# mLSTM cross-attention with decay gates, then a block-quantised gated feed-forward layer

A Trainium2 kernel in raw Bass, and a series of changes to it. Each change is traced through the code, then its result is given.

The kernel runs one raw program per engine, ordered only by semaphores, over eight batches of two 128-row chunks. A first pass normalises `x`, transposes it and the context into `qTa` and `kTa`, accumulates the gates, and starts to round the feed-forward weights block by block through `wraw`, `wy`, `wm` and `wq`. A second pass builds decay matrices in `psB` and scores in `psA`, multiplies them into `DC`, sums the heads back into `psA` and adds the carried state with `inter`, while the remaining weight units go through the same rounding. A last pass runs the gate, up and down products on tiles. A `Stage` turns a step number into a semaphore count, and a `Chain` makes an engine wait for its own earlier instruction.

## The inputs

The reference program's inputs, by name, type and shape:

~~~text
x: float32 [8, 256, 512]
ctx_2048: float32 [8, 256, 512]
L0_xattn_Wi: float32 [1536, 16]
L0_xattn_bi: float32 [16]
L0_xattn_Wf: float32 [1536, 16]
L0_xattn_bf: float32 [16]
L0_xattn_ln_scale: float32 [512]
L0_ffn_w_gate: float32 [2048, 512]
L0_ffn_w_up: float32 [2048, 512]
L0_ffn_w_down: float32 [512, 2048]
~~~

## The kernel

This version passes the check below. Parts that the changes do not touch are left out, as marked.

~~~python
import concourse.bass as bass
from concourse import mybir
from contextlib import ExitStack
F32 = mybir.dt.float32
BF16 = mybir.dt.bfloat16
I32 = mybir.dt.int32
FP8 = mybir.dt.float8e4
ALU = mybir.AluOpType
ACT = mybir.ActivationFunctionType
AX = mybir.AxisListType
P = 128
B, S, E = 8, 256, 512
NH, DH = 16, 32
HC = E // P
HPC = P // DH
NCH = S // P
INNER = 2048
IC = INNER // P
TILES = B * NCH
MXB = 32
VW = DH + 1
SPLIT = 3
DROW = 32
DCN = 6
GK = 2 * NH
UN = 1024
UB = UN // MXB
XB = NCH * E // MXB
LN_EPS = 1e-5
EPS = 1e-6
NEG = -1e30
D_MAX = 1e18
EXPO = 0x7F800000
W_UNIT = 2.0 ** -4
INV_W = float(252 << 23)
W_SLOPE = 2.0 ** 22 * 0.8125
W_BASE = 2.0 ** 23 * 0.5625 * W_UNIT
W_LOW = -6.0 * W_UNIT
W_HIGH = (2.0 ** 23 * 2.1875 + 6.0) * W_UNIT
INV_A = float((254 - 4) << 23)
ACT_MAX = 7.5 * 2.0 ** -6
W_OUT = 1.0 / (4.0 * W_UNIT)
A_OUT = 16.0
PW = 1024
PC = PW // E
PK = PW // P
PB = PW // MXB
DVE_PRE, DVE_LINKS, FFN_LINKS, POOL_PRE, POOL_LINKS = 4, 17, 6, 2, 6
class Stage:
    def __init__(self, sem, per):
        self.sem, self.per = sem, per
    def at(self, step, k):
        return step * self.per + k + 1
    def two_back(self, step, k):
        first = isinstance(step, int) and step == 0
        return self.at(step, max(k - 1, 0) if first else k - 1)
    def unit(self, w):
        return self.at(w, 1)
    def unit_before(self, w, n):
        return self.at(0, 0) if isinstance(w, int) and w < n else self.at(w, 1 - n)
class Chain:
    def __init__(self, eng, sem, per):
        self.eng, self.sem, self.per = eng, sem, per
        self.base = self.k = self.before = 0
    def link(self, ins):
        self.tag(ins)
        self.wait()
    def tag(self, ins):
        self.k += 1
        ins.then_inc(self.sem, 1)
    def wait(self):
        self.eng.wait_ge(self.sem, self.base + self.k)
    def enter(self, rounds):
        if self.k:
            self.before, self.k = self.k, 0
        self.base = rounds * self.per + self.before
    def again(self):
        assert self.k == self.per, self.k
        self.k = 0
    def leave(self, rounds):
        self.base, self.k = self.before + rounds * self.per, 0
def kernel_body(nc, x, ctx_in, wi, bi, wf, bf, ln_scale, w_gate, w_up, w_down,
# ... lines 83 to 92 left out
    with ExitStack() as st:
        def sb(name, shape, dt=F32):
            return st.enter_context(nc.sbuf_tensor(name, shape, dt))
        def sem(name):
            return st.enter_context(nc.semaphore(name))
        def stage(name, per=1):
            stages.append(Stage(sem(name), per))
            return stages[-1]
        x1_dram = nc.dram_tensor("x1_scratch", [TILES, P, E], F32, kind="Internal").ap()
        gs_dram = nc.dram_tensor("gate_split_scratch", [2 * SPLIT, P, S], BF16, kind="Internal").ap()
        g5_dram = nc.dram_tensor("gate_carry_scratch", [P, P], F32, kind="Internal").ap()
# ... lines 104 to 118 left out
        def early_part(i):
            return early[:, i * NCH * E:(i + 1) * NCH * E].rearrange("p (c e) -> p c e", c=NCH)
# ... lines 121 to 141 left out
        DC = [sb(f"DC{n}", [P, HC * P]) for n in range(DCN)]
# ... lines 143 to 176 left out
        def spent(i):
            return kTa[:, i, :, :].rearrange("p a b -> p (a b)")
# ... lines 179 to 189 left out
        psA = st.enter_context(nc.psum_tensor("psA", [P, HPC, 512], F32))
        psB = [st.enter_context(nc.psum_tensor(f"psB{i}", [P, 512], F32)) for i in range(2)]
        psC = [st.enter_context(nc.psum_tensor(f"psC{i}", [P, 512], F32)) for i in range(2)]
# ... lines 193 to 229 left out
        pow_ready = stage("pow_ready")
        m_ready = stage("m_ready")
        wn_ready = stage("wn_ready")
        wq_ready = stage("wq_ready")
        wT_mm = stage("wT_mm")
        wT_ev = stage("wT_ev")
        d_ld = sem("d_ld")
        g5b_ld = sem("g5b_ld")
        ctc_ld = sem("ctc_ld")
        xr_ld = sem("xr_ld")
        v_mm = stage("v_mm", 2)
        vp_ready = stage("vp_ready", 2)
        vw_ready = stage("vw_ready")
# ... lines 243 to 280 left out
        block = st.enter_context(nc.Block())
        def blocks(ap):
            return ap.rearrange("p (a b) -> p a b", b=MXB)
        def spread(ap, n, width=MXB):
            return ap.unsqueeze(2).broadcast_to([P, n, width])
        def settle(eng):
            eng.sem_inc(waits_carried, 1)
        def pipeline(chain, eng, step):
            step(0, 0, 0, True, False)
            with eng.Fori(0, B // 2 - 1) as i:
                for q in range(2):
                    if chain and q == 0:
                        chain.enter(i)
                    step(2 * i + q + 1, 1 - q, i + q, False, False)
                if chain:
                    chain.again()
            if chain:
                chain.leave(B // 2 - 1)
            step(B - 1, 1, B // 2 - 1, False, True)
# ... lines 300 to 313 left out
        def after(p, n):
            return 1 - p, n + p
        @block.sync
        def _(sp):
# ... lines 318 to 320 left out
            for s in out_st:
                sp.sem_inc(s, 16)
            def load_x(b, p):
                sp.dma_start(xt[p], x_v[b]).then_inc(x_ld[p], 16)
            def load_c(b, p):
                sp.dma_start(ct[p], ctx_v[b]).then_inc(c_ld[p], 16)
            def load_w(src, p, parts):
                dst = wraw[p][:, :].rearrange("p (t h) -> p t h", t=parts)
                sp.dma_start(dst, src).then_inc(w_ld[p], 16)
            load_x(0, 0)
            load_c(0, 0)
            load_w(wd_v[0], 0, HC)
            for k in range(2):
                sp.dma_start(wgt[:, :, NH * k:NH * (k + 1)], (wi_v, wf_v)[k]).then_inc(const_ld, 16)
                sp.dma_start(brow[0:1, NH * k:NH * (k + 1)],
                             (bi, bf)[k].rearrange("(a n) -> a n", a=1)).then_inc(const_ld, 16)
            load_x(1, 1)
            load_c(1, 1)
            load_w(wd_v[1], 1, HC)
            sp.dma_start(lns[:, :], ln_scale.rearrange("(a n) -> a n", a=1).broadcast_to([P, E])).then_inc(const_ld, 16)
            def pre_turn(b, p, n):
                sp.wait_ge(tr_done.sem, tr_done.at(b, 1))
                settle(sp)
                load_x(b + 2, p)
                sp.wait_ge(tr_done.sem, tr_done.at(b, 2))
                settle(sp)
                load_c(b + 2, p)
                sp.wait_ge(y_ready.sem, y_ready.unit(b))
                settle(sp)
                load_w(wd_v[b + 2], p, HC)
# ... lines 351 to 353 left out
            def load_gate(b):
                load_w(wg_v[b], 0, 2)
            def load_up(b):
                load_w(wu_v[b], 1, 2)
            def load_ctc(b):
                sp.dma_start(ctc[:, :], ctx_v[b][:, 0, :]).then_inc(ctc_ld, 16)
            def load_xr(b):
                sp.dma_start(xr, x_v[b]).then_inc(xr_ld, 16)
            def load_decay(b, p):
                rows = bass.ts(b, NH)
                for c in range(NCH):
                    r = DROW * (2 * p + c)
                    t = slice(c * P, (c + 1) * P)
                    sp.dma_start(movt[r:r + SPLIT, :, :].rearrange("s j (i t) -> s (j i) t", t=P),
                                 gs_dram[0:SPLIT, rows, t]).then_inc(d_ld, 16)
                    for s in range(SPLIT):
                        k = r + SPLIT + HC * s
                        sp.dma_start(statt[k:k + HC, :, :],
                                     gs_dram[SPLIT + s, rows, t].rearrange("(j i) t -> i j t", i=HC)).then_inc(d_ld, 16)
            def load_carry(b):
                for j in range(HPC):
                    src = g5_dram[bass.ts(HPC * b + j, HC), :].rearrange("i t -> (i t)").unsqueeze(0)
                    sp.dma_start(g5b[DH * j:DH * (j + 1), :, :].rearrange("p i t -> p (i t)"),
                                 src.broadcast_to([DH, HC * P])).then_inc(g5b_ld, 16)
            sp.wait_ge(y_ready.sem, y_ready.unit(B - 2))
            load_gate(0)
            sp.wait_ge(y_ready.sem, y_ready.unit(B - 1))
            load_up(0)
            load_ctc(0)
            sp.wait_ge(y_ready.sem, y_ready.unit(B))
            load_gate(1)
            sp.wait_ge(split_ready, 1)
            sp.dma_start(gs_dram.rearrange("s p t -> p s t"), spl[:, :, :]).then_inc(gs_st, 16)
            sp.wait_ge(g5_ready, 1)
            sp.dma_start(g5_dram, g5).then_inc(g5_st, 16)
# ... lines 389 to 393 left out
            load_carry(0)
            sp.wait_ge(y_ready.sem, y_ready.unit(B + 1))
            load_up(1)
            sp.wait_ge(tr_done.sem, tr_done.at(B - 1, 2))
            load_xr(0)
            def store_x1(b):
                sp.wait_ge(x1_ready.sem, x1_ready.at(b, 1))
                settle(sp)
                sp.dma_start(x1_dram[bass.ts(b, NCH)].rearrange("c p e -> p c e"), x1).then_inc(x1_st, 16)
            def turn(b, p, first, weights):
# ... lines 404 to 412 left out
                if weights:
                    sp.wait_ge(y_ready.sem, y_ready.unit(2 * b + B + 2))
                    settle(sp)
                    load_gate(b + 2)
# ... lines 417 to 419 left out
                if weights:
                    sp.wait_ge(y_ready.sem, y_ready.unit(2 * b + B + 3))
                    settle(sp)
                    load_up(b + 2)
# ... lines 424 to 434 left out
            def load_x1(t, p):
                sp.dma_start(x1r[p], x1_dram[t]).then_inc(x1_ld[p], 16)
# ... lines 437 to 450 left out
        def _(gp):
            nc.gpsimd.memset(ident[:, :], 0.0).then_inc(pool_init, 1)
            nc.gpsimd.memset(mhalf[:, :], -0.5)
            gp.wait_ge(pool_init, 1)
            nc.gpsimd.affine_select(out=ident[:, :], in_=ident[:, :], compare_op=ALU.not_equal, fill=1.0,
                                    base=0, pattern=[[-1, P]], channel_multiplier=1).then_inc(pool_init, 1)
            gp.wait_ge(pool_init, 2)
            nc.gpsimd.tensor_copy(identb[:, :], ident[:, :]).then_inc(pool_init, 1)
            ch = Chain(gp, pool_pre_step, 2 * POOL_PRE)
            def rsqrt(chain, dst, src, tmp, mean, negmean, bias):
                settle(gp)
                nc.gpsimd.tensor_scalar(negmean, mean, -1.0, 0.0, ALU.mult, ALU.add)
                chain.link(nc.gpsimd.tensor_scalar(tmp, src, 1.0, LN_EPS, ALU.mult, ALU.add))
                chain.link(nc.gpsimd.tensor_tensor(dst, tmp, mhalf[:, 0:NCH], ALU.pow))
                return nc.gpsimd.tensor_tensor(bias, negmean, dst, ALU.mult)
            def w_back(w, p):
                gp.wait_ge(wn_ready.sem, wn_ready.unit(w))
                settle(gp)
                nc.gpsimd.tensor_tensor(blocks(wq[p][:, :]), blocks(wq[p][:, :]), spread(ws4[p][:, :], UB),
                                        ALU.mult).then_inc(wq_ready.sem, 1)
            def x_rsqrt(b):
                gp.wait_ge(mv_ready.sem, mv_ready.at(b, 1))
                gp.wait_ge(qn_ready.sem, qn_ready.at(b, 0))
                rsqrt(ch, rs1[:, :], mv[:, :, 1], rt1[:, :], mv[:, :, 0], nm1[:, :],
                      nb1[:, :]).then_inc(rs_ready.sem, 1)
            def tables():
                gp.wait_ge(dve_init, 1)
                nc.gpsimd.affine_select(out=mask[:, :], in_=mask[:, :], compare_op=ALU.is_ge, fill=NEG,
                                        base=0, pattern=[[1, P]],
                                        channel_multiplier=-1).then_inc(tables_ready, 1)
                done = 0
                for slot in range(2 * NCH):
                    for s in range(SPLIT):
                        if done:
                            gp.wait_ge(hot_step, done)
                        nc.gpsimd.affine_select(out=hot[:, :], in_=hot[:, :], compare_op=ALU.not_equal, fill=1.0,
                                                base=-(DROW * slot + SPLIT + HC * s), pattern=[[-1, HC]],
                                                channel_multiplier=1).then_inc(hot_step, 1)
                        done += 1
                nc.gpsimd.tensor_tensor(cen[:, :], cen[:, :], ident[:, :], ALU.add).then_inc(pool_init, 1)
            def gate_weights():
                gp.wait_ge(const_ld, 16 * 5)
                nc.gpsimd.tensor_tensor(wgt[:, HC:2 * HC, :], wgt[:, HC:2 * HC, :], wgt[:, 2 * HC:3 * HC, :],
                                        ALU.add).then_inc(wgt_ready, 1)
            def pre_step(b, p, n, first, last):
                if not last:
                    x_rsqrt(b + 1)
                if not first:
                    w_back(b - 1, 1 - p)
            x_rsqrt(0)
            tables()
            gate_weights()
            pipeline(ch, gp, pre_step)
            ch = Chain(gp, pool_step, 2 * POOL_LINKS)
            def head_rsqrt(b):
                var, guess, half, root = (sm[:, k] for k in (3, 4, 2, 0))
                gp.wait_ge(he_ready.sem, he_ready.at(b, 1))
                ch.link(nc.gpsimd.tensor_tensor(half, guess, guess, ALU.mult))
                ch.link(nc.gpsimd.tensor_tensor(half, half, var, ALU.mult))
                settle(gp)
                ch.link(nc.gpsimd.tensor_scalar(half, half, -0.5, 1.5, ALU.mult, ALU.add))
                nc.gpsimd.tensor_tensor(root, guess, half, ALU.mult).then_inc(hr_ready.sem, 1)
            def residual(b):
                hn = sq.rearrange("p c h d -> p c (h d)")
                gp.wait_ge(hn_ready.sem, hn_ready.at(b, 1))
                ch.link(nc.gpsimd.tensor_tensor(hn, hn, lns[:, :].unsqueeze(1).broadcast_to([P, NCH, E]), ALU.mult))
                gp.wait_ge(xr_ld, 16 * b + 16)
                gp.wait_ge(x1_st, 16 * b + 16)
                gp.wait_ge(xn_ready.sem, xn_ready.at(b, 0))
                settle(gp)
                nc.gpsimd.tensor_tensor(x1, hn, xr, ALU.add).then_inc(x1_ready.sem, 1)
            def x1_rsqrt(b):
                gp.wait_ge(mv2_ready.sem, mv2_ready.at(b, 1))
                gp.wait_ge(xn_ready.sem, xn_ready.at(b, 0))
                rsqrt(ch, rs2[:, :], mv2[:, :, 1], rt2[:, :], mv2[:, :, 0], nm2[:, :],
                      nb2[:, :]).then_inc(rs2_ready.sem, 1)
            def weigh(b, p):
                gp.wait_ge(gT_ev, 1)
                gp.wait_ge(vp_ready.sem, vp_ready.at(b, 1))
                gp.wait_ge(state_mm.sem, state_mm.at(b, 0))
                settle(gp)
                nc.gpsimd.tensor_tensor(vw[:, :, :].rearrange("p (i j) d -> p i j d", j=HPC),
                                        vp[p][:, 0, :, :].rearrange("p (i j) d -> p i j d", j=HPC),
                                        gT[:, NCH, bass.ts(b, NH)].rearrange("p (j i) -> p i j", i=HC).unsqueeze(3)
                                        .broadcast_to([P, HC, HPC, VW]), ALU.mult).then_inc(vw_ready.sem, 1)
            def carry_q(b, p):
                gp.wait_ge(g5b_ld, 16 * HPC * b + 16 * HPC)
                if not (isinstance(b, int) and b < 2):
                    gp.wait_ge(inter_done.sem, inter_done.at(b, -1))
                settle(gp)
                nc.gpsimd.tensor_tensor(qs[p][:, :, :], qTa[:, b, :, P:S], g5b[:, :, :], ALU.mult).then_inc(qs_ready.sem, 1)
            def back_x(b):
                gp.wait_ge(xc_ready.sem, xc_ready.at(b, 1))
                settle(gp)
                nc.gpsimd.tensor_tensor(blocks(xd[:, :]), blocks(xc[:, :]), spread(xs4[:, :], XB),
                                        ALU.mult).then_inc(xq_ready.sem, 1)
            def step(b, p, n, first, last):
                if not first:
                    head_rsqrt(b - 1)
                if not first:
                    residual(b - 1)
                if not last:
                    carry_q(b + 1, 1 - p)
                w_back(2 * b + B + 1, 1)
                if not first:
                    x1_rsqrt(b - 1)
                if not last:
                    w_back(2 * b + B + 2, 0)
                    weigh(b + 1, 1 - p)
                if not first:
                    back_x(b - 1)
            w_back(B - 1, 1)
            weigh(0, 0)
            w_back(B, 0)
            carry_q(0, 0)
            pipeline(ch, gp, step)
            def back_p(t, h):
                gp.wait_ge(q_ready.sem, q_ready.at(t, h + 1))
                gp.wait_ge(pT_mm.sem, pT_mm.two_back(t, h))
                settle(gp)
                nc.gpsimd.tensor_tensor(blocks(pd[h]), blocks(pc[h]),
                                        spread(ps4[h][:, :], PB), ALU.mult).then_inc(pq_ready.sem, 1)
            def add_x1(t, p, n):
                gp.wait_ge(x1_ld[p], 16 * n + 16)
                gp.wait_ge(out_st[p], 16 * n + 16)
                gp.wait_ge(y_ev.sem, y_ev.at(t, 1))
                settle(gp)
                nc.gpsimd.tensor_tensor(yo[p], x1r[p], ya[p], ALU.add).then_inc(y_out.sem, 1)
            head_rsqrt(B - 1)
            residual(B - 1)
# ... lines 581 to 589 left out
                    for h in range(2):
                        back_p(2 * i + 2 + p, h)
                    add_x1(2 * i + 1 + p, 1 - p, i + p)
            add_x1(TILES - 1, 1, TILES // 2 - 1)
        @block.scalar
        def _(act):
            act.preload_act_table_set("natural_log_exp_and_others")
            def x_norm(b, p):
                act.wait_ge(rs_ready.sem, rs_ready.at(b, 1))
                for c in range(NCH):
                    last = nc.scalar.activation(xt[p][:, c, :], xt[p][:, c, :], ACT.Identity, scale=rs1[:, c:c + 1],
                                                bias=nb1[:, c:c + 1])
                last.then_inc(qn_ready.sem, 1)
            def copy_T(b, k):
                act.wait_ge(tr_done.sem, tr_done.at(b, k + 1))
                for c in range(NCH):
                    last = nc.scalar.activation((qTa, kTa)[k][:, b, :, c * P:(c + 1) * P],
                                                psA[:, 2 * k + c, :].rearrange("p (i t) -> p i t", i=HC), ACT.Copy)
                last.then_inc(tr_ev.sem, 1)
            def round_const(w, p):
                act.wait_ge(pow_ready.sem, pow_ready.unit(w))
                nc.scalar.activation(wm[:, :], wm[:, :], ACT.Identity, scale=W_SLOPE,
                                     bias=wbase[:, 0:1]).then_inc(m_ready.sem, 1)
            def evac_gate_up(w, which, b):
                act.wait_ge(wT_mm.sem, wT_mm.unit(w))
                nc.scalar.activation((WgT, WuT)[which][:, :, bass.ts(b, 2 * P)],
                                     psC[1][:, :].bitcast(BF16).rearrange("p (c t) -> p c t", c=HC),
                                     ACT.Copy).then_inc(wT_ev.sem, 1)
            def evac_down(w, b):
                act.wait_ge(wT_mm.sem, wT_mm.unit(w))
                nc.scalar.activation(WdT[:, bass.ts(b, 2), :].rearrange("p a b -> p (a b)"), psC[1][:, :].bitcast(BF16),
                                     ACT.Copy).then_inc(wT_ev.sem, 1)
            def pre_step(b, p, n, first, last):
                if not last:
                    x_norm(b + 1, 1 - p)
                copy_T(b, 0)
                copy_T(b, 1)
                round_const(b, p)
                if not first:
                    evac_down(b - 1, b - 1)
# ... lines 630 to 648 left out
            def copy_v(b, p, c):
                act.wait_ge(v_mm.sem, v_mm.at(b, c + 1))
                if c == 0:
                    act.wait_ge(h_done.sem, h_done.at(b - 1, 0) if not isinstance(b, int) or b else h_done.at(0, 0))
                nc.scalar.activation(vp[p][:, c, :, 0:DH], psC[0][:, :].rearrange("p (h d) -> p h d", d=DH),
                                     ACT.Copy).then_inc(vp_ready.sem, 1)
# ... lines 655 to 666 left out
            def head_power(b):
                act.wait_ge(hv_ready.sem, hv_ready.at(b, 1))
                ch.link(nc.scalar.activation(sm[:, 4], sm[:, 3], ACT.Ln))
                nc.scalar.activation(sm[:, 4], sm[:, 4], ACT.Exp, scale=-0.5).then_inc(he_ready.sem, 1)
            def copy_state(b, p):
                if not (isinstance(b, int) and b < 2):
                    act.wait_ge(inter_done.sem, inter_done.at(b, -1))
                act.wait_ge(state_mm.sem, state_mm.at(b, 1))
                nc.scalar.activation(Sst[p][:, :, :].rearrange("p i d -> p (i d)"), psC[0][:, 0:HC * VW],
                                     ACT.Copy, scale=float(DH) ** -0.5).then_inc(state_ev.sem, 1)
            def exps(b, n):
                act.wait_ge(d_mm.sem, d_mm.at(b, n + 1))
                nc.scalar.activation(DC[n % DCN][:, :], psB[n % 2][:, :], ACT.Exp).then_inc(d_exp.sem, 1)
            def copy_h(b, p, c):
                if c == 0 and not (isinstance(b, int) and b < 2):
                    act.wait_ge(hn_ready.sem, hn_ready.at(b, -1))
                if c == 0:
                    act.wait_ge(h_done.sem, h_done.at(b, HPC))
                else:
                    act.wait_ge(inter_done.sem, inter_done.at(b, 1))
                nc.scalar.activation(hf[p][:, c, :, :].rearrange("p (i j) d -> p j i d", j=HPC),
                                     psA[:, :, 0:HC * VW].rearrange("p j (i d) -> p j i d", d=VW),
                                     ACT.Copy).then_inc(h_ev.sem, 1)
            def square(b, p):
                act.wait_ge(h_ev.sem, h_ev.at(b, 2))
                act.wait_ge(x1_ready.sem, x1_ready.at(b, 0))
                nc.scalar.activation(sq, hf[p][:, :, :, 0:DH], ACT.Square).then_inc(sq_ready.sem, 1)
            def x1_norm(b):
# ... lines 695 to 700 left out
            def evac_xq(b):
                act.wait_ge(xqT_mm.sem, xqT_mm.at(b, 1))
                nc.scalar.activation(spent_b[:, b, 0:NCH * E], psC[1][:, :].bitcast(BF16), ACT.Copy).then_inc(xqT_ev.sem, 1)
# ... lines 704 to 736 left out
            def silu(t, h):
                act.wait_ge(p_ready.sem, p_ready.at(t, h))
                act.wait_ge(gate_done.sem, gate_done.at(t, h + 1))
                nc.scalar.activation(sg, psA[:, 0:PC, :].rearrange("p a b -> p (a b)"), ACT.Silu,
                                     scale=W_OUT * A_OUT).then_inc(silu_done.sem, 1)
            def pT_copy(t, h):
                act.wait_ge(down_done.sem, down_done.two_back(t, h))
                act.wait_ge(pT_mm.sem, pT_mm.at(t, h + 1))
                nc.scalar.activation(pTs[h], psB[h][:, :].bitcast(BF16), ACT.Copy).then_inc(pT_ev.sem, 1)
            def y_copy(t, p):
                act.wait_ge(down_done.sem, down_done.at(t, 2))
                act.wait_ge(y_out.sem, y_out.at(t, 0))
                nc.scalar.activation(ya[p], psC[p][:, :], ACT.Copy,
                                     scale=(W_OUT * A_OUT) ** 2).then_inc(y_ev.sem, 1)
            def tile(t, p):
                for h in range(2):
                    pT_copy(t - 1, h)
                    silu(t, h)
                y_copy(t - 1, p)
# ... lines 756 to 769 left out
        def _(ve):
# ... lines 771 to 785 left out
            def reduce_blocks(src, am):
                return nc.vector.tensor_reduce(am, src, AX.X, ALU.max, apply_absolute_value=True)
            def power(am, s4):
                return nc.vector.tensor_scalar(s4.bitcast(I32), am.bitcast(I32), EXPO, None, ALU.bitwise_and)
            def inverse(s4, inv, magic):
                return nc.vector.tensor_scalar(inv.bitcast(I32), s4.bitcast(I32), -1.0, magic, ALU.mult, ALU.add)
            def w_front(w, p, n):
                ve.wait_ge(w_ld[p], 16 * n + 16)
                ch.link(reduce_blocks(blocks(wraw[p][:, :]), wam[p][:, :]))
                ve.wait_ge(wq_ready.sem, wq_ready.unit_before(w, 2))
                ch.link(power(wam[p][:, :], ws4[p][:, :]))
                ch.link(inverse(ws4[p][:, :], winv[p][:, :], INV_W))
                nc.vector.tensor_tensor(blocks(wy[p][:, :]), blocks(wraw[p][:, :]), spread(winv[p][:, :], UB),
                                        ALU.mult).then_inc(y_ready.sem, 1)
            def w_pow(w, p):
                ve.wait_ge(y_ready.sem, y_ready.unit(w))
                ve.wait_ge(wn_ready.sem, wn_ready.unit_before(w, 1))
                nc.vector.tensor_scalar(wm[:, :].bitcast(I32), wy[p][:, :].bitcast(I32), EXPO, None,
                                        ALU.bitwise_and).then_inc(pow_ready.sem, 1)
            def w_round(w, p):
                ve.wait_ge(m_ready.sem, m_ready.unit(w))
                ch.link(nc.vector.scalar_tensor_tensor(out=wy[p][:, :], in0=wy[p][:, :], scalar=W_LOW, in1=wm[:, :],
                                                       op0=ALU.max, op1=ALU.add))
                ve.wait_ge(wT_mm.sem, wT_mm.unit_before(w, 2))
                nc.vector.scalar_tensor_tensor(out=wq[p][:, :], in0=wy[p][:, :], scalar=W_HIGH, in1=wm[:, :],
                                               op0=ALU.min, op1=ALU.subtract).then_inc(wn_ready.sem, 1)
            def x_stats(b, p, n):
                ve.wait_ge(x_ld[p], 16 * n + 16)
                ve.wait_ge(mv_ready.sem, mv_ready.at(b, 0))
                for c in range(NCH):
                    last = nc.vector.bn_stats(stt[:, c, :], xt[p][:, c, :])
                last.then_inc(st_ready.sem, 1)
                ve.wait_ge(st_ready.sem, st_ready.at(b, 1))
                ve.wait_ge(rs_ready.sem, rs_ready.at(b, 0))
                settle(ve)
                for c in range(NCH):
                    last = nc.vector.bn_aggr(mv[:, c, :], stt[:, c, :])
                last.then_inc(mv_ready.sem, 1)
            def pre_step(b, p, n, first, last):
                if not last:
                    x_stats(b + 1, *after(p, n))
                w_front(b, p, n)
                if not first:
                    w_round(b - 1, 1 - p)
                w_pow(b, p)
            x_stats(0, 0, 0)
            pipeline(ch, ve, pre_step)
            ch = Chain(ve, dve_gate_step, 0)
            ch.k = 2
            w_front(B, 0, B // 2)
            w_round(B - 1, 1)
            w_pow(B, 0)
            w_front(B + 1, 1, B // 2)
            ve.wait_ge(hot_step, 2 * NCH * SPLIT)
            nc.vector.tensor_copy(movt[:, :, :].rearrange("p j (i t) -> p j i t", t=P),
                                  hot[:, :].unsqueeze(1).unsqueeze(3).broadcast_to([P, HPC, HC, P])).then_inc(tables_ready, 1)
            ve.wait_ge(ls_ready, 1)
            ch.link(nc.vector.scalar_tensor_tensor(out=f2[:, :], in0=mn[:, :], scalar=-1.0, in1=ab[:, :],
                                                   op0=ALU.mult, op1=ALU.subtract))
            ch.link(nc.vector.tensor_tensor_scan(fc, ones, f2, 0.0, ALU.mult, ALU.add))
            ch.link(nc.vector.tensor_tensor(ga, ig, fc, ALU.subtract))
# ... lines 847 to 853 left out
            ch.link(nc.vector.tensor_copy(spl[:, 1, :], f2))
            ch.tag(nc.vector.tensor_copy(spl[:, SPLIT + 1, :], fc))
            nc.vector.tensor_tensor(spl[:, 2, :], f2, spl[:, 1, :], ALU.subtract)
            ch.wait()
            nc.vector.tensor_tensor(spl[:, SPLIT + 2, :], fc, spl[:, SPLIT + 1, :],
                                    ALU.subtract).then_inc(split_ready, 1)
            w_round(B, 0)
            w_pow(B + 1, 1)
            ch = Chain(ve, dve_step, 2 * DVE_LINKS)
            def c_mult(b, n):
                ve.wait_ge(qk_done.sem, qk_done.at(b, n + 1))
                ve.wait_ge(d_exp.sem, d_exp.at(b, n + 1))
                nc.vector.scalar_tensor_tensor(out=DC[n % DCN][:, :], in0=psA[:, n % HPC, :], scalar=float(DH) ** -0.5,
                                               in1=DC[n % DCN][:, :], op0=ALU.mult, op1=ALU.mult).then_inc(c_ready.sem, 1)
            def head_var(b, p):
                n = hf[p][:, :, :, DH]
# ... lines 870 to 880 left out
                nc.vector.scalar_tensor_tensor(out=sm[:, 3], in0=sm[:, 2], scalar=1.0 / DH, in1=sm[:, 0],
                                               op0=ALU.mult, op1=ALU.add).then_inc(hv_ready.sem, 1)
            def head_norm(b, p):
                ve.wait_ge(hr_ready.sem, hr_ready.at(b, 1))
                nc.vector.tensor_tensor(sq.rearrange("p c h d -> p (c h) d"),
                                        hf[p][:, :, :, 0:DH].rearrange("p c h d -> p (c h) d"),
                                        spread(sm[:, 0].rearrange("p c h -> p (c h)"), NCH * NH),
                                        ALU.mult).then_inc(hn_ready.sem, 1)
            def x1_stats(b):
                ve.wait_ge(x1_ready.sem, x1_ready.at(b, 1))
# ... lines 891 to 897 left out
            def x1_round(b):
                flat = xn.rearrange("p c e -> p (c e)")
                ve.wait_ge(xn_ready.sem, xn_ready.at(b, 1))
                ch.link(reduce_blocks(blocks(flat), xam[:, :]))
                ve.wait_ge(xq_ready.sem, xq_ready.at(b, 0))
                ch.link(power(xam[:, :], xs4[:, :]))
                ch.link(inverse(xs4[:, :], xinv[:, :], INV_A))
                settle(ve)
                ch.link(nc.vector.tensor_tensor(blocks(x8[:, :]), blocks(flat), spread(xinv[:, :], XB), ALU.mult,
                                                saturate=False))
                ve.wait_ge(xqT_mm.sem, xqT_mm.at(b, 0))
                settle(ve)
                nc.vector.tensor_scalar(xc[:, :], x8[:, :], ACT_MAX, -ACT_MAX, ALU.min,
                                        ALU.max).then_inc(xc_ready.sem, 1)
            def step(b, p, n, first, last):
# ... lines 913 to 915 left out
                    head_var(b - 1, 1 - p)
                if not last:
                    w_front(2 * b + B + 2, 0, b + B // 2 + 1)
                w_round(2 * b + B + 1, 1)
                if not first:
                    head_norm(b - 1, 1 - p)
                for k in range(HPC, 2 * HPC):
                    c_mult(b, k)
                if not last:
                    w_pow(2 * b + B + 2, 0)
                if not first:
                    x1_stats(b - 1)
                if not last:
                    w_front(2 * b + B + 3, 1, b + B // 2 + 1)
                    w_round(2 * b + B + 2, 0)
                if not first:
                    x1_round(b - 1)
                if not last:
                    w_pow(2 * b + B + 3, 1)
            pipeline(ch, ve, step)
            head_var(B - 1, 1)
            head_norm(B - 1, 1)
            fch = Chain(ve, dve_ffn_step, 2 * FFN_LINKS)
            def pair(t, h):
                ve.wait_ge(silu_done.sem, silu_done.at(t, h + 1))
                ve.wait_ge(up_done.sem, up_done.at(t, h + 1))
                nc.vector.tensor_tensor(pr, sg, psA[:, PC:2 * PC, :].rearrange("p a b -> p (a b)"),
                                        ALU.mult).then_inc(p_ready.sem, 1)
                ve.wait_ge(p_ready.sem, p_ready.at(t, h + 1))
                fch.link(reduce_blocks(blocks(pr), pam[:, :]))
# ... lines 946 to 969 left out
        def _(pe):
# ... lines 971 to 990 left out
            def gate_bias():
                pe.wait_ge(dve_init, 1)
                pe.wait_ge(const_ld, 16 * 5)
                pe.wait_ge(wgt_ready, 1)
                nc.tensor.matmul(psC[0][:, :].rearrange("p (a k) -> p a k", k=GK), ones[0:1, 0:P],
                                 brow[0:1, :].unsqueeze(1).broadcast_to([1, B * NCH, GK]), start=True, stop=False,
                                 skip_group_check=True)
            def gates(b):
                pe.wait_ge(tr_ev.sem, tr_ev.at(b, 2))
                settle(pe)
                for c in range(NCH):
                    for k in range(2 * HC):
                        src = (qTa if k < HC else kTa)[:, b, k % HC, c * P:(c + 1) * P]
                        last = nc.tensor.matmul(gate_out[:, b, c, :], src, wgt[:, k, :], start=False,
                                                stop=k == 2 * HC - 1, skip_group_check=True)
                return last
            def w_transpose(w, p, order):
                pe.wait_ge(wT_ev.sem, wT_ev.unit_before(w, 1))
                pe.wait_ge(wq_ready.sem, wq_ready.unit(w))
                dst = psC[1][:, :].bitcast(BF16)
                for s, d in order:
                    last = nc.tensor.transpose(dst[:, d * P:(d + 1) * P], wq[p][:, s * P:(s + 1) * P], identb[:, :])
                last.then_inc(wT_mm.sem, 1)
            rows_order = [(t * HC + c, c * 2 + t) for c in range(HC) for t in range(2)]
            cols_order = [(t * 2 + k, k * HC + t) for k in range(2) for t in range(HC)]
            def pre_step(b, p, n, first, last):
                transpose_q(b, p, first)
                transpose_k(b, p, n, first)
                if first:
                    gate_bias()
                else:
                    gates(b - 1)
                    w_transpose(b - 1, 1 - p, cols_order)
            for b in range(B):
                pre_step(b, b % 2, b // 2, b == 0, b == B - 1)
            gates(B - 1).then_inc(gate_mm, 1)
            w_transpose(B - 1, 1, cols_order)
            pe.wait_ge(gn_ready, 1)
            for k in range(2):
                for c in range(NCH):
                    last = nc.tensor.transpose(psB[0][:, k * S + c * P:k * S + (c + 1) * P], gn[:, k, c, :], ident[:, :])
            last.then_inc(gtr_mm, 1)
            def centre(b, c):
# ... lines 1034 to 1042 left out
            def state(b):
# ... lines 1044 to 1050 left out
                last.then_inc(state_mm.sem, 1)
            def qk(b, c):
                pe.wait_ge(h_ev.sem, h_ev.at(b, c))
                settle(pe)
                for i4 in range(HC):
                    for j in range(HPC):
                        r = slice(DH * j, DH * (j + 1))
                        last = nc.tensor.matmul(psA[:, j, i4 * P:(i4 + 1) * P], kTa[r, b, i4, c * P:(c + 1) * P],
                                                qTa[r, b, i4, c * P:(c + 1) * P], start=True, stop=True)
                        if i4 == HC - 1:
                            last.then_inc(qk_done.sem, 1)
            def decay(b, p, n):
                c, j = divmod(n, HPC)
                if n == 0:
                    pe.wait_ge(d_ld, 16 * NCH * (1 + SPLIT) * b + 16 * NCH * (1 + SPLIT))
                if not (isinstance(b, int) and b == 0 and n < 2):
                    pe.wait_ge(d_exp.sem, d_exp.at(b, n - 1))
                r = slice(DROW * (2 * p + c), DROW * (2 * p + c + 1))
                nc.tensor.matmul(psB[n % 2][:, :].rearrange("p (i t) -> p i t", i=HC), identb[:, :], mask[:, :].unsqueeze(1).broadcast_to([P, HC, P]),
                                 start=True, stop=False, skip_group_check=True)
                nc.tensor.matmul(psB[n % 2][:, :], statt[r, j, :], movt[r, j, :], start=False, stop=True,
                                 skip_group_check=True).then_inc(d_mm.sem, 1)
            def heads(b, p, n):
                c, j = divmod(n, HPC)
                if j == 0:
                    pe.wait_ge(vp_ready.sem, vp_ready.at(b, c + 1))
                pe.wait_ge(c_ready.sem, c_ready.at(b, n + 1))
                for i4 in range(HC):
                    last = nc.tensor.matmul(psA[:, j, i4 * VW:(i4 + 1) * VW], DC[n % DCN][:, i4 * P:(i4 + 1) * P],
                                            vp[p][:, c, HPC * i4 + j, :], start=i4 == 0, stop=c == 0, skip_group_check=True)
                last.then_inc(h_done.sem, 1)
            def inter(b, p):
                pe.wait_ge(state_ev.sem, state_ev.at(b, 1))
                pe.wait_ge(qs_ready.sem, qs_ready.at(b, 1))
                for i4 in range(HC):
                    for j in range(HPC):
                        r = slice(DH * j, DH * (j + 1))
                        last = nc.tensor.matmul(psA[:, j, i4 * VW:(i4 + 1) * VW], qs[p][r, i4, :], Sst[p][r, i4, :],
                                                start=False, stop=True, skip_group_check=True)
                last.then_inc(inter_done.sem, 1)
            def x_transpose(b):
                pe.wait_ge(xq_ready.sem, xq_ready.at(b, 1))
                dst = psC[1][:, :].bitcast(BF16)
                for k in range(NCH * HC):
                    last = nc.tensor.transpose(dst[:, k * P:(k + 1) * P], xd[:, k * P:(k + 1) * P], identb[:, :])
                last.then_inc(xqT_mm.sem, 1)
            def decay_qk(b, p):
                decay(b, p, 0)
                qk(b, 0)
                decay(b, p, 1)
            def step(b, p, n, first, last):
# ... lines 1102 to 1108 left out
                if b >= 2:
                    pe.wait_ge(wT_ev.sem, wT_ev.unit(2 * b + B))
                    x_transpose(b - 2)
                state(b)
# ... lines 1113 to 1126 left out
            centre(0, 0)
            pe.wait_ge(gexp_ready, 2)
            for k in range(NCH + 1):
                src = e2[:, k * P:(k + 1) * P] if k < NCH else wj[:, 0:P]
                last = nc.tensor.transpose(psB[1][:, k * P:(k + 1) * P], src, ident[:, :])
            last.then_inc(gT_mm, 1)
            pe.wait_ge(tables_ready, 2)
            pe.wait_ge(ls_ready, 1)
            pe.wait_ge(gT_ev, 1)
            decay_qk(0, 0)
            decay(0, 0, 2)
            decay(0, 0, 3)
            for b in range(B):
                step(b, b % 2, b // 2, b == 0, b == B - 1)
            def gate(t, b, q, h):
                pe.wait_ge(silu_done.sem, silu_done.at(t, h))
# ... lines 1143 to 1177 left out
            pe.wait_ge(h_ev.sem, h_ev.at(B - 1, 2))
            pe.wait_ge(wT_ev.sem, wT_ev.unit(3 * B - 1))
            for h in range(2):
                gate(0, 0, 0, h)
# ... lines 1182 to 1194 left out
_INS = ['x', 'ctx_2048', 'L0_xattn_Wi', 'L0_xattn_bi', 'L0_xattn_Wf', 'L0_xattn_bf', 'L0_xattn_ln_scale',
        'L0_ffn_w_gate', 'L0_ffn_w_up', 'L0_ffn_w_down']
_OUTS = [((8, 256, 512), 'float32')]
def kernel(**inputs):
# ... lines 1199 to 1204 left out
    for name in _INS:
        a = _np.ascontiguousarray(inputs[name])
        arrays[f"in_{name}_dram"] = a
        args.append(nc.dram_tensor(f"in_{name}_dram", a.shape, _mybir.dt.from_np(a.dtype), kind="ExternalInput").ap())
    for i, (shape, dtype) in enumerate(_OUTS):
        dt = _mybir.dt.from_np(_np.dtype(dtype))
        args.append(nc.dram_tensor(f"out_{i}_dram", shape, dt, kind="ExternalOutput").ap())
# ... lines 1212 to 1215 left out
~~~

## The check

Each version is built for the chip and then run in the instruction-level simulator with its race detector on. The run must end, and the outputs must be finite and agree with the reference within bounds. A version can fail by a data race (a PSUM bank conflict among them), a semaphore race, a deadlock, NaN or inf, wrong values, a read of memory that it has not written, or a refusal by the build. The simulator fills memory that was never written with NaN and refuses most reads of bytes that still belong to an earlier tile.

## Change 1, to the kernel above

~~~diff
--- before.py
+++ after.py
@@ -463,11 +463,6 @@
                 chain.link(nc.gpsimd.tensor_scalar(tmp, src, 1.0, LN_EPS, ALU.mult, ALU.add))
                 chain.link(nc.gpsimd.tensor_tensor(dst, tmp, mhalf[:, 0:NCH], ALU.pow))
                 return nc.gpsimd.tensor_tensor(bias, negmean, dst, ALU.mult)
-            def w_back(w, p):
-                gp.wait_ge(wn_ready.sem, wn_ready.unit(w))
-                settle(gp)
-                nc.gpsimd.tensor_tensor(blocks(wq[p][:, :]), blocks(wq[p][:, :]), spread(ws4[p][:, :], UB),
-                                        ALU.mult).then_inc(wq_ready.sem, 1)
             def x_rsqrt(b):
                 gp.wait_ge(mv_ready.sem, mv_ready.at(b, 1))
                 gp.wait_ge(qn_ready.sem, qn_ready.at(b, 0))
@@ -495,8 +490,6 @@
             def pre_step(b, p, n, first, last):
                 if not last:
                     x_rsqrt(b + 1)
-                if not first:
-                    w_back(b - 1, 1 - p)
             x_rsqrt(0)
             tables()
             gate_weights()
@@ -551,17 +544,13 @@
                     residual(b - 1)
                 if not last:
                     carry_q(b + 1, 1 - p)
-                w_back(2 * b + B + 1, 1)
                 if not first:
                     x1_rsqrt(b - 1)
                 if not last:
-                    w_back(2 * b + B + 2, 0)
                     weigh(b + 1, 1 - p)
                 if not first:
                     back_x(b - 1)
-            w_back(B - 1, 1)
             weigh(0, 0)
-            w_back(B, 0)
             carry_q(0, 0)
             pipeline(ch, gp, step)
             def back_p(t, h):
@@ -792,14 +781,12 @@
             def w_front(w, p, n):
                 ve.wait_ge(w_ld[p], 16 * n + 16)
                 ch.link(reduce_blocks(blocks(wraw[p][:, :]), wam[p][:, :]))
-                ve.wait_ge(wq_ready.sem, wq_ready.unit_before(w, 2))
                 ch.link(power(wam[p][:, :], ws4[p][:, :]))
                 ch.link(inverse(ws4[p][:, :], winv[p][:, :], INV_W))
                 nc.vector.tensor_tensor(blocks(wy[p][:, :]), blocks(wraw[p][:, :]), spread(winv[p][:, :], UB),
                                         ALU.mult).then_inc(y_ready.sem, 1)
             def w_pow(w, p):
                 ve.wait_ge(y_ready.sem, y_ready.unit(w))
-                ve.wait_ge(wn_ready.sem, wn_ready.unit_before(w, 1))
                 nc.vector.tensor_scalar(wm[:, :].bitcast(I32), wy[p][:, :].bitcast(I32), EXPO, None,
                                         ALU.bitwise_and).then_inc(pow_ready.sem, 1)
             def w_round(w, p):
@@ -809,6 +796,10 @@
                 ve.wait_ge(wT_mm.sem, wT_mm.unit_before(w, 2))
                 nc.vector.scalar_tensor_tensor(out=wq[p][:, :], in0=wy[p][:, :], scalar=W_HIGH, in1=wm[:, :],
                                                op0=ALU.min, op1=ALU.subtract).then_inc(wn_ready.sem, 1)
+            def w_back(w, p):
+                ve.wait_ge(wn_ready.sem, wn_ready.unit(w))
+                nc.vector.tensor_tensor(blocks(wq[p][:, :]), blocks(wq[p][:, :]), spread(ws4[p][:, :], UB),
+                                        ALU.mult).then_inc(wq_ready.sem, 1)
             def x_stats(b, p, n):
                 ve.wait_ge(x_ld[p], 16 * n + 16)
                 ve.wait_ge(mv_ready.sem, mv_ready.at(b, 0))
@@ -827,6 +818,7 @@
                 w_front(b, p, n)
                 if not first:
                     w_round(b - 1, 1 - p)
+                    w_back(b - 1, 1 - p)
                 w_pow(b, p)
             x_stats(0, 0, 0)
             pipeline(ch, ve, pre_step)
@@ -834,6 +826,7 @@
             ch.k = 2
             w_front(B, 0, B // 2)
             w_round(B - 1, 1)
+            w_back(B - 1, 1)
             w_pow(B, 0)
             w_front(B + 1, 1, B // 2)
             ve.wait_ge(hot_step, 2 * NCH * SPLIT)
@@ -858,6 +851,7 @@
             nc.vector.tensor_tensor(spl[:, SPLIT + 2, :], fc, spl[:, SPLIT + 1, :],
                                     ALU.subtract).then_inc(split_ready, 1)
             w_round(B, 0)
+            w_back(B, 0)
             w_pow(B + 1, 1)
             ch = Chain(ve, dve_step, 2 * DVE_LINKS)
             def c_mult(b, n):
@@ -919,6 +913,7 @@
                 w_round(2 * b + B + 1, 1)
                 if not first:
                     head_norm(b - 1, 1 - p)
+                w_back(2 * b + B + 1, 1)
                 for k in range(HPC, 2 * HPC):
                     c_mult(b, k)
                 if not last:
@@ -928,6 +923,7 @@
                 if not last:
                     w_front(2 * b + B + 3, 1, b + B // 2 + 1)
                     w_round(2 * b + B + 2, 0)
+                    w_back(2 * b + B + 2, 0)
                 if not first:
                     x1_round(b - 1)
                 if not last:
~~~

The change moves `w_back` from the Pool engine to the Vector engine, placing a call after each `w_round`, and drops the waits on `wq_ready` in `w_front` and on `wn_ready` in `w_pow`. Two things are to be checked: whether each rewrite of `ws4[p]` and `wm` still follows its last reader, and whether `w_back` raises `wq_ready` once per unit, in the order `w_transpose` expects.

`ws4[p]` is written by `power` and read by `inverse` and `w_back`. `w_front(w + 2)` first issues `reduce_blocks`, and `ch.link` waits for it before `power`. `w_back(w)` stands ahead of that instruction on the Vector queue, which the Trainium skill's page "PSUM — Partial Sum Buffer" calls strict FIFO: `w_back(B - 1, 1)` precedes `w_front(B + 1, 1)`, for example. `wm` is last read by the second instruction of `w_round`, which raises `wn_ready`. `w_back` of that unit waits for this count and stands between the `w_round` and the next `w_pow`, in `pre_step`, in the middle lines and twice in `step`. Both rewrites follow their readers.

`pre_step` calls `w_back` for units 0 to 6, the lines after it for 7 and 8, and `step` for 9 to 23 in ascending order. That is 24 calls with one increment each, and `wq_ready.unit(w)` grows by one per unit. The increment sits on the multiplication that scales `wq[p]`, so `w_transpose` meets scaled data. `w_back` waits only for the `w_round` ahead of it, and `head_norm(b - 1)`, which stands between them in `step`, came before it on Pool too, through the `hn_ready` wait of `residual(b - 1)`, so nothing stalls.

Verdict: it passes the check.

Result: the version passed the check.

## Change 2, to the kernel above

~~~diff
--- before.py
+++ after.py
@@ -685,7 +685,7 @@
                 else:
                     act.wait_ge(inter_done.sem, inter_done.at(b, 1))
                 nc.scalar.activation(hf[p][:, c, :, :].rearrange("p (i j) d -> p j i d", j=HPC),
-                                     psA[:, :, 0:HC * VW].rearrange("p j (i d) -> p j i d", d=VW),
+                                     psA[:, :, :].rearrange("p j (i t) -> p j i t", i=HC)[:, :, :, 0:VW],
                                      ACT.Copy).then_inc(h_ev.sem, 1)
             def square(b, p):
                 act.wait_ge(h_ev.sem, h_ev.at(b, 2))
@@ -1075,9 +1075,13 @@
                 if j == 0:
                     pe.wait_ge(vp_ready.sem, vp_ready.at(b, c + 1))
                 pe.wait_ge(c_ready.sem, c_ready.at(b, n + 1))
+                values = vp[p][:, c, :, :].rearrange("p h d -> p (h d)")
                 for i4 in range(HC):
-                    last = nc.tensor.matmul(psA[:, j, i4 * VW:(i4 + 1) * VW], DC[n % DCN][:, i4 * P:(i4 + 1) * P],
-                                            vp[p][:, c, HPC * i4 + j, :], start=i4 == 0, stop=c == 0, skip_group_check=True)
+                    own = (HPC * i4 + j) * VW
+                    left = min(own, NH * VW - P)
+                    to = i4 * P - (own - left)
+                    last = nc.tensor.matmul(psA[:, j, to:to + P], DC[n % DCN][:, i4 * P:(i4 + 1) * P],
+                                            values[:, left:left + P], start=i4 == 0, stop=c == 0, skip_group_check=True)
                 last.then_inc(h_done.sem, 1)
             def inter(b, p):
                 pe.wait_ge(state_ev.sem, state_ev.at(b, 1))
@@ -1085,7 +1089,7 @@
                 for i4 in range(HC):
                     for j in range(HPC):
                         r = slice(DH * j, DH * (j + 1))
-                        last = nc.tensor.matmul(psA[:, j, i4 * VW:(i4 + 1) * VW], qs[p][r, i4, :], Sst[p][r, i4, :],
+                        last = nc.tensor.matmul(psA[:, j, i4 * P:i4 * P + VW], qs[p][r, i4, :], Sst[p][r, i4, :],
                                                 start=False, stop=True, skip_group_check=True)
                 last.then_inc(inter_done.sem, 1)
             def x_transpose(b):
~~~

The change widens each matmul in `heads` to P columns of `vp`, spaces the head groups P columns apart in `psA`, and adjusts `inter` and `copy_h`. Two things are to be checked: whether each window, shifted by `own - left`, stays off the VW columns that other groups keep in its bank, and whether `inter` and `copy_h` address the columns where `heads` puts its own head.

A bank of `psA` holds 512 columns for one `j`, and `values` has 16 × 33 = 528. For `i4` from 0 to 2, `own` is at most 363, below 400, so `left` equals `own` and the windows are columns 0–127, 128–255 and 256–383. For `i4` = 3, `own` is 396, 429, 462 or 495, `left` is 396 or 400, and `to` is 384, 355, 322 or 289. Group 2 keeps columns 256–288, so the lowest window begins one column past it, and none passes 511. Only `i4 == 0` has `start`; as the Trainium skill's page "PSUM — Partial Sum Buffer" states, that clears the bank's bits. Each kept column is then written by one window, and only spare columns accumulate foreign products. The scores in the bank have been used by then: `c_ready.at(b, n + 1)` follows their reading.

The own head lies `own - left` into its window, at column `i4 * P`. `inter` adds at `i4 * P:i4 * P + VW`, and `copy_h` cuts the bank into four runs of 128 and takes `0:VW`: columns 0, 128, 256 and 384, the same places.

Verdict: it passes the check.

Result: the version passed the check.

## Change 3, on top of change 2

~~~diff
--- before.py
+++ after.py
@@ -1089,7 +1089,7 @@
                 for i4 in range(HC):
                     for j in range(HPC):
                         r = slice(DH * j, DH * (j + 1))
-                        last = nc.tensor.matmul(psA[:, j, i4 * P:i4 * P + VW], qs[p][r, i4, :], Sst[p][r, i4, :],
+                        last = nc.tensor.matmul(psA[:, j, i4 * VW:(i4 + 1) * VW], qs[p][r, i4, :], Sst[p][r, i4, :],
                                                 start=False, stop=True, skip_group_check=True)
                 last.then_inc(inter_done.sem, 1)
             def x_transpose(b):
~~~

The change makes `inter` write its products to `psA` at a column spacing of `VW` instead of `P`. Two things are to be checked: whether the columns `inter` accumulates into are those where `heads` left the same head's sums and `copy_h` reads them, and whether its `start=False` matmuls meet in `psA` only contents they are meant to add to.

In the version it starts from, `heads` leaves the sums of head `HPC * i4 + j` in bank `j` at columns `i4 * P` onward: 0–32, 128–160, 256–288 and 384–416. `copy_h` reads exactly those, through `[:, :, :, 0:VW]` on runs of 128. With `VW` = 33 the changed `inter` writes columns 0–32, 33–65, 66–98 and 99–131. Only `i4` = 0 agrees. For `i4` = 1, 2 and 3, twelve of the sixteen heads, the product of `qs[p]` and `Sst[p]` does not reach the sums of its head, so the second chunk loses its carried state.

The matmuls of `inter` have `start=False`, and the windows of `heads` have set the bits of columns 0–127 and 128–255, so every product adds to what is there. Columns 33–127 hold leftovers of the wide first window that `copy_h` never reads. Columns 128–131, however, are the first four of group 1, and the last four columns of the group 3 product are added onto them. `copy_h` for `c` = 1 waits for `inter_done` and copies these sums into `hf[p]`. The output for rows of the second chunk is wrong.

Verdict: it gives wrong values.

Result: the version gave wrong values.

~~~text
output 0 (8, 256, 512): relative error 1.927e-01 (under 2e-2 is asked for); farthest at (2, 135, 225): 6.478732585906982 for -3.5750465393066406
~~~

## Change 4, to the kernel above

~~~diff
--- before.py
+++ after.py
@@ -233,7 +233,7 @@
         wq_ready = stage("wq_ready")
         wT_mm = stage("wT_mm")
         wT_ev = stage("wT_ev")
-        d_ld = sem("d_ld")
+        d_ld = [[sem(f"d_ld{p}{c}") for c in range(NCH)] for p in range(2)]
         g5b_ld = sem("g5b_ld")
         ctc_ld = sem("ctc_ld")
         xr_ld = sem("xr_ld")
@@ -327,17 +327,10 @@
             def load_w(src, p, parts):
                 dst = wraw[p][:, :].rearrange("p (t h) -> p t h", t=parts)
                 sp.dma_start(dst, src).then_inc(w_ld[p], 16)
-            load_x(0, 0)
-            load_c(0, 0)
-            load_w(wd_v[0], 0, HC)
             for k in range(2):
-                sp.dma_start(wgt[:, :, NH * k:NH * (k + 1)], (wi_v, wf_v)[k]).then_inc(const_ld, 16)
-                sp.dma_start(brow[0:1, NH * k:NH * (k + 1)],
-                             (bi, bf)[k].rearrange("(a n) -> a n", a=1)).then_inc(const_ld, 16)
-            load_x(1, 1)
-            load_c(1, 1)
-            load_w(wd_v[1], 1, HC)
-            sp.dma_start(lns[:, :], ln_scale.rearrange("(a n) -> a n", a=1).broadcast_to([P, E])).then_inc(const_ld, 16)
+                load_x(k, k)
+                load_w(wd_v[k], k, HC)
+                load_c(k, k)
             def pre_turn(b, p, n):
                 sp.wait_ge(tr_done.sem, tr_done.at(b, 1))
                 settle(sp)
@@ -365,11 +358,11 @@
                     r = DROW * (2 * p + c)
                     t = slice(c * P, (c + 1) * P)
                     sp.dma_start(movt[r:r + SPLIT, :, :].rearrange("s j (i t) -> s (j i) t", t=P),
-                                 gs_dram[0:SPLIT, rows, t]).then_inc(d_ld, 16)
+                                 gs_dram[0:SPLIT, rows, t]).then_inc(d_ld[p][c], 16)
                     for s in range(SPLIT):
                         k = r + SPLIT + HC * s
                         sp.dma_start(statt[k:k + HC, :, :],
-                                     gs_dram[SPLIT + s, rows, t].rearrange("(j i) t -> i j t", i=HC)).then_inc(d_ld, 16)
+                                     gs_dram[SPLIT + s, rows, t].rearrange("(j i) t -> i j t", i=HC)).then_inc(d_ld[p][c], 16)
             def load_carry(b):
                 for j in range(HPC):
                     src = g5_dram[bass.ts(HPC * b + j, HC), :].rearrange("i t -> (i t)").unsqueeze(0)
@@ -495,11 +488,12 @@
             def pre_step(b, p, n, first, last):
                 if not last:
                     x_rsqrt(b + 1)
+                if first:
+                    tables()
+                    gate_weights()
                 if not first:
                     w_back(b - 1, 1 - p)
             x_rsqrt(0)
-            tables()
-            gate_weights()
             pipeline(ch, gp, pre_step)
             ch = Chain(gp, pool_step, 2 * POOL_LINKS)
             def head_rsqrt(b):
@@ -593,6 +587,11 @@
             add_x1(TILES - 1, 1, TILES // 2 - 1)
         @block.scalar
         def _(act):
+            for k in range(2):
+                act.dma_start(wgt[:, :, NH * k:NH * (k + 1)], (wi_v, wf_v)[k]).then_inc(const_ld, 16)
+                act.dma_start(brow[0:1, NH * k:NH * (k + 1)],
+                              (bi, bf)[k].rearrange("(a n) -> a n", a=1)).then_inc(const_ld, 16)
+            act.dma_start(lns[:, :], ln_scale.rearrange("(a n) -> a n", a=1).broadcast_to([P, E])).then_inc(const_ld, 16)
             act.preload_act_table_set("natural_log_exp_and_others")
             def x_norm(b, p):
                 act.wait_ge(rs_ready.sem, rs_ready.at(b, 1))
@@ -822,10 +821,12 @@
                     last = nc.vector.bn_aggr(mv[:, c, :], stt[:, c, :])
                 last.then_inc(mv_ready.sem, 1)
             def pre_step(b, p, n, first, last):
+                if first:
+                    w_front(b, p, n)
                 if not last:
                     x_stats(b + 1, *after(p, n))
-                w_front(b, p, n)
-                if not first:
+                if not first:
+                    w_front(b, p, n)
                     w_round(b - 1, 1 - p)
                 w_pow(b, p)
             x_stats(0, 0, 0)
@@ -1020,11 +1021,13 @@
                     gate_bias()
                 else:
                     gates(b - 1)
-                    w_transpose(b - 1, 1 - p, cols_order)
+                    if not last:
+                        w_transpose(b - 1, 1 - p, cols_order)
             for b in range(B):
                 pre_step(b, b % 2, b // 2, b == 0, b == B - 1)
             gates(B - 1).then_inc(gate_mm, 1)
-            w_transpose(B - 1, 1, cols_order)
+            for b in (B - 2, B - 1):
+                w_transpose(b, b % 2, cols_order)
             pe.wait_ge(gn_ready, 1)
             for k in range(2):
                 for c in range(NCH):
@@ -1061,8 +1064,8 @@
                             last.then_inc(qk_done.sem, 1)
             def decay(b, p, n):
                 c, j = divmod(n, HPC)
-                if n == 0:
-                    pe.wait_ge(d_ld, 16 * NCH * (1 + SPLIT) * b + 16 * NCH * (1 + SPLIT))
+                if j == 0:
+                    pe.wait_ge(d_ld[p][c], 16 * (1 + SPLIT) * (b // 2 + 1))
                 if not (isinstance(b, int) and b == 0 and n < 2):
                     pe.wait_ge(d_exp.sem, d_exp.at(b, n - 1))
                 r = slice(DROW * (2 * p + c), DROW * (2 * p + c + 1))
@@ -1130,10 +1133,12 @@
                 src = e2[:, k * P:(k + 1) * P] if k < NCH else wj[:, 0:P]
                 last = nc.tensor.transpose(psB[1][:, k * P:(k + 1) * P], src, ident[:, :])
             last.then_inc(gT_mm, 1)
+            qk(0, 0)
             pe.wait_ge(tables_ready, 2)
             pe.wait_ge(ls_ready, 1)
             pe.wait_ge(gT_ev, 1)
-            decay_qk(0, 0)
+            decay(0, 0, 0)
+            decay(0, 0, 1)
             decay(0, 0, 2)
             decay(0, 0, 3)
             for b in range(B):
~~~

The change splits `d_ld` by parity and chunk, issues the constant loads from the Scalar queue, and reorders early work, including `tables`, `w_front`, `w_transpose(B - 2)` and `qk(0, 0)`. Two things are to be checked: whether each `d_ld[p][c]` threshold implies that all the rows `decay` reads have landed, and whether every wait in the reordered startup can be met without a cycle between engines.

`load_decay` issues four DMAs per chunk, one into `movt` and `SPLIT` = 3 into `statt`, all on `d_ld[p][c]`: 64 counts per batch of that parity. At `j == 0`, `decay` waits for `16 * (1 + SPLIT) * (b // 2 + 1)`, 64 for batch 0 and 256 for batch 7, the sum over the batches of that parity through `b`. No other parity or chunk can supply a count. The next load on the semaphore refills the same rows, and the diff leaves its place as the passing kernel has it.

The five constant DMAs wait for nothing, so `const_ld` reaches 80. On Pool, `x_rsqrt(1)` now precedes `tables` and `gate_weights`; it needs `x_stats(1)` and `x_norm`, which need loads and `rs_ready` from `x_rsqrt(0)`, never `wgt_ready`. `w_front(0)`, moved ahead of `x_stats(1)`, needs a load issued without a wait. `gates(B - 1)` needs `copy_T(B - 1, 1)`, which stands before `evac_down(B - 2)` on Scalar, so the late `w_transpose(B - 2)` closes no circle. `qk(0, 0)` overwrites `psA` after `gates(B - 1)` awaited `tr_ev`, raised once `copy_T` had read it.

Verdict: it passes the check.

Result: the version passed the check.

## Change 5, to the kernel above

~~~diff
--- before.py
+++ after.py
@@ -799,7 +799,6 @@
                                         ALU.mult).then_inc(y_ready.sem, 1)
             def w_pow(w, p):
                 ve.wait_ge(y_ready.sem, y_ready.unit(w))
-                ve.wait_ge(wn_ready.sem, wn_ready.unit_before(w, 1))
                 nc.vector.tensor_scalar(wm[:, :].bitcast(I32), wy[p][:, :].bitcast(I32), EXPO, None,
                                         ALU.bitwise_and).then_inc(pow_ready.sem, 1)
             def w_round(w, p):
~~~

The change removes from `w_pow` the wait on `wn_ready` for the preceding unit, leaving only its wait on `y_ready`. Two things are to be checked: whether the write of `wm` by `w_pow` is ordered after the last read of `wm` in the preceding `w_round`, and whether the write of `wm` by `round_const`, released by `pow_ready`, is ordered after that read too.

`pre_step` runs `w_front(b, p, n)`, `w_round(b - 1, 1 - p)` and then `w_pow(b, p)`. In the first pass of the loop `b` is 1. The one wait left in `w_pow(1, 1)` is `y_ready.unit(1)` = 3, raised by the last instruction of `w_front(1, 1)`, which precedes `w_round(0, 0)` on the Vector queue. In `w_round(0, 0)`, `ch.link` waits for the first `scalar_tensor_tensor` only. The second reads `wy[0]` and `in1=wm[:, :]`, writes `wq[0]` and raises `wn_ready`. `w_pow(1, 1)` comes next and writes `wm` with no wait for that read. Queue order does not replace it: the Trainium skill's page "VectorE: DVE Perf Modes" says that a Vector instruction which is not held can start before the earlier one has finished. Every operand here starts at partition 0, so nothing holds it.

`round_const` writes `wm` after `pow_ready.unit(w)`, which `w_pow` raises. It has no wait on `wn_ready`, and for unit 1 its only tie to the read in `w_round(0, 0)` runs through `w_pow`. The write by `w_pow` comes earlier and is already unordered: a data race on `wm`.

Verdict: it fails with a data race.

Result: the version failed with a data race.

~~~text
RaceCondition: Single-core race (core 0)
WRITE(wm) without proper synchronization with prior op READ(wm) which is DVE instruction #39, but this WRITE is only synchronized with DVE instructions through #38.
Prior Instruction I-1886 : DVE TensorScalarPtr wait:S[wT_mm]>=R[DVE_tmp_1841] out=[dt.bfloat16@wq0_set:[[1024, 128], [1, 1024]]] in=[dt.float32@wy0_set:[[1024, 128], [1, 1024]], 1146880.375, dt.float32@wm_set:[[1024, 128], [1, 1024]]] op0=AluOpType.min reverse0=False op1=AluOpType.subtract reverse1=False apply_transpose=False is_tensor_scalar_addr=False is_scalar_tensor_tensor=True is_tensor_tensor_scan=False negate_second_output=False  update:S[wn_ready]++1
[cut]
~~~

## Change 6, on top of change 4

~~~diff
--- before.py
+++ after.py
@@ -1133,12 +1133,10 @@
                 src = e2[:, k * P:(k + 1) * P] if k < NCH else wj[:, 0:P]
                 last = nc.tensor.transpose(psB[1][:, k * P:(k + 1) * P], src, ident[:, :])
             last.then_inc(gT_mm, 1)
-            qk(0, 0)
             pe.wait_ge(tables_ready, 2)
             pe.wait_ge(ls_ready, 1)
             pe.wait_ge(gT_ev, 1)
-            decay(0, 0, 0)
-            decay(0, 0, 1)
+            decay_qk(0, 0)
             decay(0, 0, 2)
             decay(0, 0, 3)
             for b in range(B):
~~~

The change drops the early `qk(0, 0)` and calls `decay_qk(0, 0)` after the three waits, so that `qk(0, 0)` falls between the first two `decay` calls. Two things are to be checked: whether `c_mult` and the other engines can proceed until `qk_done` rises from the later place, and whether the `d_ld[p][c]` wait at `j == 0` still precedes every `decay` that reads those rows.

`decay_qk(0, 0)` issues `decay(0, 0, 0)`, `qk(0, 0)` and `decay(0, 0, 1)`. `c_mult(0, 0)` waits for `qk_done` and `d_exp`, and it stands on the Vector queue after `split_ready`, `w_round(B, 0)` and `w_pow(B + 1, 1)`. What the Tensor engine awaits before `qk(0, 0)` is produced earlier: the Vector engine raises `tables_ready` to 2 by its copy into `movt`, waits for `ls_ready` after that, and raises `split_ready`, behind which the gate rows are stored, all before any `c_mult`. The wait on `gT_ev` stood ahead of `decay(0, 0, 0)`, which `c_mult(0, 0)` needs through `d_exp`, before the change too. `exps(0, 0)` waits only for `d_mm`, which `decay(0, 0, 0)` raises ahead of `qk(0, 0)`. `decay(0, 0, 2)` and `decay(0, 0, 3)` wait for `d_exp`, not for `c_ready`. No circle closes, and the scores go to `psA` while `decay` uses `psB`.

For `n` = 0, `divmod(n, HPC)` gives `c` = 0 and `j` = 0, so `decay(0, 0, 0)` waits for `d_ld[0][0]` at 64, the four DMAs of that chunk. The calls with `n` = 1, 2 and 3 follow it on the same engine and read the same rows. `qk(0, 0)` between them reads `kTa` and `qTa`, never `statt` or `movt`, so every reader stands behind the wait.

Verdict: it passes the check.

Result: the version passed the check.
